# Causal attention with q/k normalisation, then a gated int-weight feed-forward

A Trainium2 kernel in raw Bass, and a series of changes to it. Each change is traced through the code, then its result is given.

The kernel runs three phases, `project`, `attend` and `finish`, over 4096 tokens in eight chunks of 512. In `project` the PE multiplies high and low float32r parts, DVE and Pool normalise the q and k rows, the PE turns them, and ACT and DVE split the turned rows into `part_hi` and `part_lo`, which SP stores to DRAM. Squared rows, summed per head by matmuls with `select`, give a bound that picks the attention branch through `keep["flags"]`. `attend` accumulates scores, sums and context per group of four heads, and `finish` applies the output projection, the normalisations and the feed-forward. The engines run their own streams, and counting semaphores with starting credits order every reuse of a slot or a PSUM bank within a phase.

## The inputs

The reference program's inputs, by name, type and shape:

~~~text
L0_attn_x: float32 [1, 4096, 512]
L0_attn_Wqkv: float32 [512, 1536]
L0_attn_q_ln_scale: float32 [512]
L0_attn_k_ln_scale: float32 [512]
L0_attn_out_W: float32 [512, 512]
L0_ffn_gate_w: int32 [2048, 512]
L0_ffn_gate_scale: float32 [2048]
L0_ffn_up_w: int32 [2048, 512]
L0_ffn_up_scale: float32 [2048]
L0_ffn_down_w: int32 [512, 2048]
L0_ffn_down_scale: float32 [512]
~~~

## The kernel

This version passes the check below. Parts that the changes do not touch are left out, as marked.

~~~python
from contextlib import ExitStack
import concourse.bass as bass
from concourse import mybir
F32 = mybir.dt.float32
F32R = mybir.dt.float32r
BF16 = mybir.dt.bfloat16
I32 = mybir.dt.int32
ALU = mybir.AluOpType
ACT = mybir.ActivationFunctionType
AX = mybir.AxisListType
P = 128
KIB = 1024
S = 4096
D = 512
HEADS = 16
HD = D // HEADS
INNER = 2048
CH = 512
NCH = S // CH
ST = CH // P
DC = D // P
HG = P // HD
NG = HEADS // HG
IC = INNER // P
KB = S // P
QK_EPS = 1e-6
LN_EPS = 1e-5
ZERO_POINT = 128.0
BOUND = 60.0
WHOLE = 4096.0
ROWS = 3 * HD + 2
AHEAD = 3
# ... lines 33 to 43 left out
def one_load(sp, dr, keep, j, s):
    sp.dma_start(keep["keys"][3 * HD:ROWS, j, :, :].bitcast(F32), dr["one_rows"].rearrange("a (h s) -> a h s", h=HG)).then_inc(s, 16)
def query_load(sp, dr, keep, g, ch, b, s):
    for r, src in enumerate(("q_hi", "q_hi", "q_lo")):
# ... lines 48 to 53 left out
def value_load(sp, dr, to, g, j, s):
    sp.dma_start(to, dr["v"].rearrange("(b p) (g d) -> p b g d", p=P, d=P)[:, j * ST:(j + 1) * ST, bass.ds(g, 1), :]
                 .rearrange("p b g d -> p b (g d)")).then_inc(s, 16)
HALF = 2
HC = HALF * P
FRONT = 7
BLOCKS = 3 * IC // ST
def ctx_load(sp, dr, keep, n, h):
    sp.dma_start(keep["cp_lo"][:, h, :, :].bitcast(F32),
                 dr["ctx"].rearrange("(g r) s -> r g s", r=P)[:, :, bass.ds(n * CH + h * HC, HC)]).then_inc(keep["ctx_in"][h], 16)
def x_load(sp, io, keep, n, h):
    sp.dma_start(keep["x_res"][:, h, :, :], io["x"].rearrange("(m t p) d -> m p t d", t=HALF, p=P)[bass.ds(n * 2 + h, 1)]
                 .rearrange("m p t d -> (m p) t d")).then_inc(keep["x_res_in"][h], 16)
def inv_load(sp, dr, keep, n):
    for h in range(HG):
        sp.dma_start(keep["y_raw"][h * HD:(h + 1) * HD, :, :],
                     dr["inverse"].rearrange("n (g h) s -> n h g s", h=HG)[bass.ds(n, 1), h, :, :]
                     .to_broadcast([HD, NG, CH])).then_inc(keep["inv_ready"], 16)
def weight_load(sp, dr, keep, to, j):
    sp.dma_start(to.bitcast(F32), dr["wq"].rearrange("(b t) p d -> b p t d", t=ST)[j]).then_inc(keep["weights_in"][j], 16)
def store_chunk(sp, dr, keep, g, ch):
    sp.wait_ge(keep["sums_taken"], NCH * g + ch + 2)
    sp.nop(nofuse=True)
    sp.dma_start(dr["sums"].rearrange("n (g h) s -> n g h s", h=HG)[ch, bass.ds(g, 1), :, :]
                 .rearrange("g h s -> (g h) s"), keep["sums_out"][0:P:HD, ch % 2, :]).then_inc(keep["ctx_stored"][ch % 2], 16)
    sp.wait_ge(keep["ctx_taken"], NCH * g + ch + 2)
    sp.nop(nofuse=True)
    sp.dma_start(dr["ctx"].rearrange("(g r) s -> g r s", r=P)[bass.ds(g, 1), :, ch * CH:(ch + 1) * CH]
                 .rearrange("g r s -> (g r) s"), keep["ctx_out"][:, ch % 2, :]).then_inc(keep["ctx_stored"][ch % 2], 16)
def context(dve, keep, n, h):
# ... lines 84 to 86 left out
    if h == 0:
        dve.wait_ge(keep["inv_ready"], 16 * HG * n + 16 * HG)
    scaled = keep["y_raw"][:, :, h * HC:(h + 1) * HC]
    dve.tensor_tensor(scaled, cp_lo[:, h, :, :].bitcast(F32), scaled, ALU.mult).then_inc(keep["c_scaled"], 1)
    dve.wait_ge(keep["c_scaled"], k + 1)
    dve.tensor_copy(cp_hi[:, h, :, :], scaled).then_inc(keep["c_high"], 1)
    dve.wait_ge(keep["c_high"], k + 1)
    dve.tensor_tensor(cp_lo[:, h, :, :], scaled, cp_hi[:, h, :, :].bitcast(F32), ALU.subtract).then_inc(keep["c_ready"], 1)
def project(nc, io, dr, keep):
    ACCS = 4
    NU, NJ = 3 * ST, 2 * DC
    WT = 3 * IC // NCH
    usual = [(st, m) for st in range(ST) for m in range(3)]
    final = [(st, m) for st in range(ST) for m in range(2)] + [(st, 2) for st in range(ST)]
    x_parts = {0: (0,), 1: (1, 2), 2: (3,)}
    def plan(before, after):
        units = usual if after else final
        jobs = [[] for _ in units]
        if before:
            for i in range(NJ):
                jobs[2 + i if after else 1 + i * 6 // (NJ - 1)].append((False, i))
        if not after:
            for i in range(NJ):
                jobs[8 + i // 2].append((True, i))
        return list(zip(units, jobs))
    with ExitStack() as c:
        sb = lambda n, s, d=F32: c.enter_context(nc.sbuf_tensor(n, s, d))
        at = lambda n, s, offset, d=F32: nc.alloc_sbuf_tensor_at(n, s, d, offset=offset)
        sem = lambda n: c.enter_context(nc.semaphore(n))
# ... lines 116 to 119 left out
        x_lo = at("x_lo", [P, 2, DC, CH], keys_at + 48 * KIB, F32R)
        ow_raw = at("ow_raw", [P, NG, D], queries_at)
        wq_int = at("wq_int", [P, 2, D], queries_at + 8 * KIB, I32)
        wq_f = at("wq_f", [P, 2, D], queries_at + 12 * KIB)
        part_hi = at("part_hi", [P, 4, CH], queries_at + 16 * KIB, F32R)
        w_hi = sb("w_hi", [P, DC, 3 * D], F32R)
        w_lo = sb("w_lo", [P, DC, 3 * D], F32R)
        normed = sb("normed_qk", [P, 2, 2, ST, D])
        part_lo = at("part_lo", [P, 4, CH], keep["cp_hi_at"], F32R)
        squares = sb("squares", [P, 2, CH], BF16)
        ow_hi, ow_lo = keep["ow_hi"], keep["ow_lo"]
        v_out = sb("v_out", [P, 2, D])
        ident = sb("ident", [P, P])
        select = sb("select", [P, DC, P], BF16)
        stats = sb("stats", [P, 6])
        mv = sb("mv", [P, 2, 2])
        veps = sb("veps", [P, 2])
        rstd = sb("rstd", [P, 2])
        minus_half = sb("minus_half", [P, 1])
        quarter = sb("quarter", [P, DC])
        scales = sb("scales", [P, 2, DC])
        mix = sb("mix", [P, DC])
        mix_root = sb("mix_root", [P, DC])
        norm_max = sb("norm_max", [P, 2, NCH])
        norm_top = sb("norm_top", [P, 2])
        check = sb("check", [P, 2])
        check_top = sb("check_top", [1, 2])
        limits = sb("limits", [1, 2])
        flag_f = sb("flag_f", [1, 2])
        zeros = sb("zeros", [P, 2 * HEADS * S // P // 4])
        one_fill = sb("one_fill", [2 * HG, CH])
        whole = keep["whole"]
        turn = [c.enter_context(nc.psum_tensor(f"turn{i}", [P, 512], F32)) for i in range(2)]
        acc = [c.enter_context(nc.psum_tensor(f"acc{i}", [P, 512], F32)) for i in range(ACCS)]
        norms = [c.enter_context(nc.psum_tensor(f"norms_{n}", [P, 512], F32)) for n in "qk"]
        x_in = [sem(f"x_in{dc}") for dc in range(DC)]
        x_high = sem("x_high")
        x_low = sem("x_low")
        wqkv_in = [keep["weights_in"][3 * dc:3 * dc + 3] for dc in range(DC)]
        w_high_done = sem("w_high_done")
        w_low_done = sem("w_low_done")
        ident_ready = sem("ident_ready")
        scales_ready = sem("scales_ready")
        dconst = sem("dconst")
        scales_in = sem("scales_in")
        turned = sem("turned")
        high_done = sem("high_done")
        low_done = sem("low_done")
# ... lines 168 to 190 left out
        def _(sp):
            def load_x(n, dc):
                sp.dma_start(x_raw[:, dc, :], xs[dc][:, bass.ds(n * CH, CH)]).then_inc(x_in[dc], 16)
            for dc in range(DC):
                load_x(0, dc)
                for m in range(3):
                    cols = slice(m * D, (m + 1) * D)
                    sp.dma_start(w_raw[:, dc, cols], io["wqkv"][dc * P:(dc + 1) * P, cols]).then_inc(wqkv_in[dc][m], 16)
            sp.dma_start(scales[:, 0, :], io["q_scale"]).then_inc(scales_in, 16)
            sp.dma_start(scales[:, 1, :], io["k_scale"]).then_inc(scales_in, 16)
            sp.wait_ge(dconst, 1)
            for u in range(4):
                sp.dma_start(dr["shift"].rearrange("a h (p u s) -> u (a h p) s", u=4, p=4)[u], zeros[:]).then_inc(zero_stored, 16)
            sp.dma_start(dr["one_rows"].rearrange("a (h s) -> (a h) s", h=HG), one_fill[:]).then_inc(zero_stored, 16)
            sp.dma_start(ow_raw[:], io["out_w"].rearrange("(g r) e -> r g e", r=P)).then_inc(ow_in, 16)
            for s_, k in ((parts_stored, 32), (v_stored, 16), (wq_stored, 16)):
                for one in s_:
# ... lines 208 to 216 left out
            def body(n, c, par, before, after, half):
                for dc in range(DC if after else 0):
                    sp.wait_ge(x_low, DC * n + dc + 1)
                    sp.nop(nofuse=True)
                    load_x(n + 1, dc)
                for u, ((st, m), jobs) in enumerate(plan(before, after)):
                    if m == 2:
                        sp.wait_ge(v_taken, ST * n + st + 1)
                        sp.nop(nofuse=True)
                        sp.dma_start(dr["v"].rearrange("(t p) d -> t p d", p=P)[bass.ds(n * ST + st, 1)].rearrange("t p d -> (t p) d"),
                                     v_out[:, st % 2, :]).then_inc(v_stored[st % 2], 16)
                    for own, i in jobs:
                        o = n if own else c
                        sp.wait_ge(high_done, NJ * o + i + 1 + 2)
                        sp.nop(nofuse=True)
                        sp.wait_ge(low_done, NJ * o + i + 1 + 2)
                        sp.nop(nofuse=True)
                        g = i % DC
                        for part, to in ((part_hi, ("q_hi", "k_hi")), (part_lo, ("q_lo", "k_lo"))):
                            sp.dma_start(dr[to[i // DC]][g * P:(g + 1) * P, bass.ds(o * CH, CH)], part[:, i % 4, :].bitcast(F32))\
                               .then_inc(parts_stored[i % 4], 16)
                    if u % 2 == 0:
                        e = u // 2
                        sp.wait_ge(floated, WT * n + e + 1)
                        sp.nop(nofuse=True)
                        store_float(n, e)
                        if after or e + 2 < WT:
                            load_int(n, e + 2)
                    if not after and u in (1, 3, 5):
                        ahead(u // 2)
            def ahead(j):
                if j == 0:
                    sp.wait_ge(w_low_done, 3 * DC)
                    sp.nop(nofuse=True)
                    sp.wait_ge(zero_stored, 80)
                    sp.nop(nofuse=True)
                    for one in parts_stored:
# ... lines 254 to 267 left out
        def _(pool):
# ... lines 269 to 272 left out
            pool.wait_ge(dconst, 4)
            pool.tensor_tensor(mix_root[:], mix[:], quarter[:], ALU.pow).then_inc(scales_ready, 1)
            def root(n, st, i):
                pool.wait_ge(var_ready, 2 * ST * n + 2 * st + i + 1)
# ... lines 277 to 288 left out
        def _(pe):
# ... lines 290 to 316 left out
            def job(o, par, i):
                pe.wait_ge(high_done, NJ * o + i + 1)
                pe.wait_ge(low_done, NJ * o + i + 1)
                pe.wait_ge(qk_normed, 2 * ST * o + 2 * ST)
                for st in range(ST):
                    g = i % DC
                    ins = pe.transpose(turn[i % 2][:, st * P:(st + 1) * P], normed[:, par, i // DC, st, g * P:(g + 1) * P], ident[:])
                ins.then_inc(turned, 1)
            def norm(o, i):
                pe.wait_ge(sq_ready, NJ * o + i + 1)
                if i % DC == 0:
                    pe.wait_ge(norms_read, 2 * o + i // DC + 1)
                g = i % DC
                pe.matmul(norms[i // DC][:], select[:, g, :], squares[:, i % 2, :],
                          start=g == 0, stop=g == DC - 1).then_inc(norms_done, 1)
            def body(n, c, par, before, after, half):
                steps = plan(before, after)
                units = [x for x, _ in steps]
                due = []
                for u, (_, jobs) in enumerate(steps):
                    if before or u >= 3:
                        unit(n, c, par, units, u)
                    elif u == 0:
                        for dc in range(DC):
                            pe.wait_ge(x_low, dc + 1)
                            for m in range(3):
                                pe.wait_ge(w_low_done, 3 * dc + m + 1)
                                ins = product(acc[m], par, 0, m, dc)
                                if dc == DC - 1:
                                    ins.then_inc(acc_full, 1)
                    for own, i in jobs:
                        o = n if own else c
                        job(o, par if own else 1 - par, i)
                        if len(due) > 1:
                            norm(*due.pop(0))
                        due.append((o, i))
                    if not jobs and due:
                        norm(*due.pop(0))
                while due:
                    norm(*due.pop(0))
            pe.wait_ge(ident_ready, 1)
            pe.wait_ge(dconst, 3)
            over_chunks(pe, body)
            pe.wait_ge(high_done, NJ * NCH + 2)
            pe.wait_ge(low_done, NJ * NCH + 2)
            pe.wait_ge(fin, 3)
            for k in range(2):
# ... lines 364 to 366 left out
        def _(act):
            def high_x(n, par, dc):
                act.wait_ge(x_in[dc], 16 * n + 16)
                act.activation(x_hi[:, par, dc, :], x_raw[:, dc, :], ACT.Copy).then_inc(x_high, 1)
            for dc in range(DC):
                high_x(0, 0, dc)
                for m in range(3):
                    cols = slice(m * D, (m + 1) * D)
                    act.wait_ge(wqkv_in[dc][m], 16)
                    act.activation(w_hi[:, dc, cols], w_raw[:, dc, cols], ACT.Copy).then_inc(w_high_done, 1)
            act.wait_ge(scales_ready, 2)
            act.sem_inc(norms_done, 2)
            def high(o, i):
                act.wait_ge(turned, NJ * o + i + 1)
                b = turn[i % 2]
                act.wait_ge(parts_stored[i % 4], 64 * o + 32 * (i // 4) + 32)
                act.wait_ge(norms_done, NJ * o + i + 1)
                g = i % DC
                act.activation(squares[:, i % 2, :], b[:], ACT.Square, scale=mix_root[:, g:g + 1]).then_inc(sq_ready, 1)
                act.activation(part_hi[:, i % 4, :], b[:], ACT.Copy, scale=scales[:, i // DC, g:g + 1]).then_inc(high_done, 1)
            def take_v(n, u, st):
                act.wait_ge(acc_full, NU * n + u + 1)
                act.wait_ge(v_stored[st % 2], 32 * n + 16 * (st // 2) + 16)
                act.activation(v_out[:, st % 2, :], acc[u % ACCS][:], ACT.Copy).then_inc(v_taken, 1)
            def turn_float(n, e):
                b = e % 2
                act.wait_ge(int_in[b], 16 * (WT // 2) * n + 16 * (e // 2) + 16)
                act.wait_ge(wq_stored[b], 16 * (WT // 2) * n + 16 * (e // 2) + 16)
                act.wait_ge(whole_done, WT * n + e + 1)
                act.activation(wq_f[:, b, :], wq_int[:, b, :], ACT.Copy, bias=-ZERO_POINT).then_inc(floated, 1)
            def body(n, c, par, before, after, half):
                for u, ((st, m), jobs) in enumerate(plan(before, after)):
                    if not before and u == 4:
                        act.wait_ge(ow_in, 16)
                        act.activation(ow_hi[:], ow_raw[:], ACT.Copy).then_inc(ow_high, 1)
                    if m == 1 and after and st in x_parts:
                        if before and st == 0:
                            act.wait_ge(acc_full, NU * n)
                        for dc in x_parts[st]:
                            high_x(n + 1, 1 - par, dc)
                    if m == 2:
                        take_v(n, u, st)
                    for own, i in jobs:
                        high(n if own else c, i)
                    if u % 2 == 0:
                        turn_float(n, u // 2)
            over_chunks(act, body)
        @block.vector
        def _(dve):
            dve.memset(whole[:], 0.0).then_inc(whole_done, 2)
            dve.memset(minus_half[:], -0.5)
            dve.memset(quarter[:], 0.25)
            dve.memset(limits[:, 0:1], BOUND * BOUND)
            dve.memset(limits[:, 1:2], WHOLE)
            dve.memset(one_fill[:], 1.0)
            dve.memset(zeros[:], 0.0).then_inc(dconst, 1)
            dve.memset(select[:], 0.0).then_inc(dconst, 1)
            dve.wait_ge(dconst, 2)
            for g in range(DC):
                for h in range(HG):
                    ins = dve.memset(select[h * HD:(h + 1) * HD, g, g * HD + h:g * HD + h + 1], 1.0)
            ins.then_inc(dconst, 1)
            def low_x(n, par, dc):
                dve.wait_ge(x_high, DC * n + dc + 1)
                dve.tensor_tensor(x_lo[:, par, dc, :], x_raw[:, dc, :], x_hi[:, par, dc, :].bitcast(F32), ALU.subtract).then_inc(x_low, 1)
            for dc in range(DC):
                low_x(0, 0, dc)
                for m in range(3):
                    cols = slice(m * D, (m + 1) * D)
                    dve.wait_ge(w_high_done, 3 * dc + m + 1)
                    dve.tensor_tensor(w_lo[:, dc, cols], w_raw[:, dc, cols], w_hi[:, dc, cols].bitcast(F32), ALU.subtract)\
# ... lines 438 to 441 left out
            dve.wait_ge(vstat, 1)
            dve.tensor_scalar(mix_root[:], mix[:], root_hd, None, ALU.mult).then_inc(vstat, 1)
            dve.wait_ge(vstat, 2)
            dve.tensor_tensor(mix[:], mix_root[:], mix_root[:], ALU.mult).then_inc(dconst, 1)
            dve.tensor_scalar(scales[:, 0, :], scales[:, 0, :], root_hd, None, ALU.mult).then_inc(scales_ready, 1)
            dve.sem_inc(norms_read, 2)
            def low(o, i):
                g = i % DC
                dve.wait_ge(high_done, NJ * o + i + 1 + 2)
                dve.scalar_tensor_tensor(part_lo[:, i % 4, :], turn[i % 2][:], scales[:, i // DC, g:g + 1],
                                         part_hi[:, i % 4, :].bitcast(F32), ALU.mult, ALU.subtract).then_inc(low_done, 1)
# ... lines 453 to 457 left out
                dve.nop(nofuse=True)
                dve.bn_aggr(mv[:, i, :], stats[:]).then_inc(vstat, 1)
                dve.wait_ge(vstat, 4 * ST * n + k + 2)
                dve.tensor_scalar(veps[:, i:i + 1], mv[:, i, 1:2], QK_EPS, None, ALU.add).then_inc(var_ready, 1)
            def apply(n, par, u, st, i):
                dve.wait_ge(rstd_ready, 2 * ST * n + 2 * st + i + 1)
                dve.tensor_scalar(normed[:, par, i, st, :], acc[u % ACCS][:], mv[:, i, 0:1], rstd[:, i:i + 1],
                                  ALU.subtract, ALU.mult).then_inc(qk_normed, 1)
            def top(o, i):
                dve.wait_ge(norms_done, NJ * o + DC * (i + 1) + 2)
                dve.tensor_reduce(norm_max[:, i, bass.ds(o, 1)], norms[i][:], AX.X, ALU.max).then_inc(norms_read, 1)
            def widest(n, e):
                dve.wait_ge(floated, WT * n + e + 1)
                dve.tensor_reduce(whole[:, bass.ds(n * WT + e, 1)], wq_f[:, e % 2, :], AX.X, ALU.max, apply_absolute_value=True).then_inc(whole_done, 1)
            def body(n, c, par, before, after, half):
                steps = plan(before, after)
                waiting = []
                tops = []
                for u, ((st, m), jobs) in enumerate(steps):
                    if m < 2:
                        measure(n, u, st, m)
                    for w in waiting:
                        apply(*w)
                    waiting = [(n, par, u, st, m)] if m < 2 else []
                    if m == 2 and after and st in x_parts:
                        for dc in x_parts[st]:
                            low_x(n + 1, 1 - par, dc)
                    for t in tops:
                        if t[2] <= u:
                            top(*t[:2])
                    tops = [t for t in tops if t[2] > u]
                    for own, i in jobs:
                        low(n if own else c, i)
                        if i % DC == DC - 1:
                            tops.append((n if own else c, i // DC, u + 3))
                    if u % 2:
                        widest(n, u // 2)
                for t in tops:
                    top(*t[:2])
            over_chunks(dve, body)
            dve.wait_ge(whole_done, 2 + WT * NCH)
            dve.tensor_reduce(check[:, 1:2], whole[:], AX.X, ALU.max).then_inc(fin, 1)
            dve.wait_ge(norms_read, 2 + 2 * NCH)
            dve.tensor_reduce(norm_top[:], norm_max[:], AX.X, ALU.max).then_inc(fin, 1)
            dve.wait_ge(fin, 2)
            dve.tensor_tensor(check[:, 0:1], norm_top[:, 0:1], norm_top[:, 1:2], ALU.mult).then_inc(fin, 1)
            dve.wait_ge(check_turned, 1)
            dve.tensor_reduce(check_top[:], turn[0][0:1, 0:2 * P].rearrange("a (k p) -> a k p", k=2), AX.X, ALU.max).then_inc(fin, 1)
            dve.wait_ge(fin, 4)
            dve.tensor_tensor(flag_f[:], check_top[:], limits[:], ALU.is_gt).then_inc(fin, 1)
            dve.wait_ge(fin, 5)
            dve.tensor_copy(keep["flags"][0:1, 0:2], flag_f[:]).then_inc(fin, 1)
def attend(nc, io, dr, keep):
    LAG = 3
    TOTAL_LAG = 3
    PB = 6
    RING = 3
    RUN_FROM, RUN_TO = 4, 3
    PE_SUMS = 11
    steps = []
    for ch in range(NCH):
        short, full = list(range(ST * ch, ST * (ch + 1))), list(range(ST * ch))
        while short or full:
            steps += [(ch, q.pop(0)) for q in (short, full) if q]
    NS = len(steps)
# ... lines 523 to 527 left out
    Q_CREDIT = 2 * (NS - last[q_chunks[0][-1]])
    V_CREDIT = NS - first[NCH - 1]
    A_CREDIT = PB
    def cut(t):
        ch, kb = steps[t]
        return max(0, kb - ST * ch) * P
    def diagonal(t):
        return steps[t][1] >= ST * steps[t][0]
    def place(t):
        return t - first[steps[t][0]]
    late = [t for t in range(NS) if not diagonal(t) and place(t) >= 2 * ST]
    pe_sums = {late[(2 * i + 1) * len(late) // (2 * PE_SUMS)] for i in range(PE_SUMS)}
    def by_pe(t):
        return t in pe_sums
    adds = [t for t in range(NS) if not by_pe(t)]
    NA = len(adds)
    assert NS % PB == 0 and 2 * NS % RING == 0
    NM = sum(diagonal(t) for t in range(NS))
    def adds_before(t):
        return adds_before(t + NS) - NA if t < 0 else sum(a < t for a in adds)
    def masks_before(t):
        return sum(diagonal(x) for x in range(t))
# ... lines 550 to 555 left out
    with ExitStack() as c:
        sb = lambda n, s, d=F32: c.enter_context(nc.sbuf_tensor(n, s, d))
        sem = lambda n: c.enter_context(nc.semaphore(n))
# ... lines 559 to 564 left out
        FLAT = HG * CH // P
        flat = sb("flat", [P, FLAT])
        flat_inv = sb("flat_inv", [P, FLAT])
        score = [c.enter_context(nc.psum_tensor(f"score{i}", [P, 2, CH], F32)) for i in range(RING)]
        ctx = c.enter_context(nc.psum_tensor("ctx_acc", [P, CH], F32))
        sums = c.enter_context(nc.psum_tensor("sums_acc", [P, CH], F32))
# ... lines 571 to 585 left out
        g_scored = sem("g_scored")
        g_copied = sem("g_copied")
        g_masked = sem("g_masked")
        g_read = sem("g_read")
        g_top = sem("g_top")
        g_turned = sem("g_turned")
        g_split = sem("g_split")
        g_out = sem("g_out")
        g_ident = sem("g_ident")
        block = c.enter_context(nc.Block())
        units = [(ch, h, qt, kc) for ch in range(NCH) for h in range(HG) for qt in range(ST) for kc in range(ch + 1)]
        NU = len(units)
        edges = [u for u, (ch, _, _, kc) in enumerate(units) if kc == ch]
        g_copy = total[:, 0, 0:2, :]
        g_part = total[:, 1, 0, 0:NCH]
        g_max = total[:, 1, 1, 0:P]
        g_idt = total[:, 1, 2, 0:P]
        g_hi = probs[:, 0, 0, 0:P].bitcast(F32R)
        g_lo = probs[:, 0, 1, 0:P].bitcast(F32R)
        g_full = probs[:, 0, 2, 0:P]
        def value(kb):
            return keep["first_values"][:, kb, :] if kb < ST else values[:, kb - ST, :]
        @block.sync
        def _(sp):
# ... lines 610 to 615 left out
            with sp.If(general):
# ... lines 617 to 622 left out
                with sp.Fori(0, NG) as g:
# ... lines 624 to 627 left out
                    for ch in range(NCH):
                        done = [u for u, x in enumerate(units) if x[0] < ch]
                        if ch:
                            sp.wait_ge(g_scored, NU * g + len(done))
                            sp.nop(nofuse=True)
                        query_load(sp, dr, keep, g, ch, 0, g_in)
# ... lines 634 to 697 left out
            group(0, None)
            sp.dma_start(keep["gate_scale"][:], io["gate_scale"]).then_inc(keep["small_in"], 16)
            sp.dma_start(keep["up_scale"][:], io["up_scale"]).then_inc(keep["small_in"], 16)
            sp.dma_start(keep["whole"][:], io["down_scale"].rearrange("(a h) -> a h", a=1).to_broadcast([P, D]))\
              .then_inc(keep["small_in"], 16)
# ... lines 703 to 716 left out
        def _(pool):
            general = pool.value_load(keep["flags"][0:1, 0:1], min_val=0, max_val=1)
            with pool.If(general):
# ... lines 720 to 725 left out
                with pool.Fori(0, NG) as g:
                    for e, u in enumerate(edges):
                        qt = units[u][2]
                        pool.wait_ge(g_copied, len(edges) * g + e + 1)
                        pool.nop(nofuse=True)
                        pool.affine_select(out=g_copy[:, e % 2, :], in_=g_copy[:, e % 2, :], compare_op=ALU.is_ge,
                                           fill=-3.0e38, base=qt * P, pattern=[[-1, CH]], channel_multiplier=1)\
                            .then_inc(g_masked, 1)
            for g in range(NG):
                for t in range(NS):
                    if diagonal(t):
# ... lines 737 to 739 left out
                        pool.affine_select(out=view, in_=view, compare_op=ALU.is_ge, fill=0.0, base=0,
                                           pattern=[[0, HG], [1, P]], channel_multiplier=-1).then_inc(masked, 1)
        @block.tensor
        def _(pe):
            general = pe.value_load(keep["flags"][0:1, 0:1], min_val=0, max_val=1)
            with pe.If(general):
                pe.sem_inc(g_read, 2)
                with pe.Fori(0, NG) as g:
# ... lines 748 to 753 left out
                    pe.wait_ge(g_ident, 2)
                    pe.wait_ge(g_top, len(edges) * (g + 1))
                    pe.transpose(score[2][:, 0, 0:P], g_max, g_idt).then_inc(g_turned, 1)
                    pe.wait_ge(g_split, g + 2)
# ... lines 758 to 762 left out
            def scores(g, u):
                t, p = divmod(u, 2)
                ch, kb = steps[t]
                if p == 0 and t in first:
                    mine = q_chunks[q_buffer[ch]]
                    pe.wait_ge(q_in[q_buffer[ch]], 64 * len(mine) * g + 64 * (mine.index(ch) + 1))
                if p == 0 and kb == ST * ch:
                    pe.wait_ge(k_in[ch], 48 * g + 64)
# ... lines 771 to 826 left out
        def _(act):
            general = act.value_load(keep["flags"][0:1, 0:1], min_val=0, max_val=1)
            with act.If(general):
                with act.Fori(0, NG) as g:
                    for e, u in enumerate(edges):
                        act.wait_ge(g_scored, NU * g + u + 1)
                        if e >= 2:
                            act.wait_ge(g_top, len(edges) * g + e - 1)
                        act.activation(g_copy[:, e % 2, :], score[u % 2][:, 0, :], ACT.Copy).then_inc(g_copied, 1)
            act.sem_inc(exped, RING)
# ... lines 837 to 858 left out
        def _(dve):
# ... lines 860 to 862 left out
            with dve.If(general):
                with dve.Fori(0, NG) as g:
                    for u, (ch, h, qt, kc) in enumerate(units):
                        if kc == 0 and u:
                            dve.wait_ge(g_top, len(edges) * g + sum(x < u for x in edges))
                        if kc < ch:
                            dve.wait_ge(g_scored, NU * g + u + 1)
                            dve.tensor_reduce(g_part[:, kc:kc + 1], score[u % 2][:, 0, :], AX.X, ALU.max).then_inc(g_read, 1)
                        else:
                            e = edges.index(u)
                            dve.wait_ge(g_masked, len(edges) * g + e + 1)
                            dve.tensor_reduce(g_part[:, kc:kc + 1], g_copy[:, e % 2, :], AX.X, ALU.max).then_inc(g_read, 1)
                            dve.wait_ge(g_read, NU * g + u + 1 + 2)
# ... lines 876 to 889 left out
            def take_sums(g, ch):
                dve.wait_ge(totaled, NCH * g + ch + 1 + 2)
                dve.wait_ge(ctx_stored[ch % 2], 32 * (NCH // 2) * g + 32 * (ch // 2) + 32)
                dve.tensor_copy(sums_out[:, ch % 2, :], sums[:]).then_inc(sums_taken, 1)
# ... lines 894 to 911 left out
                    if t == first[NCH - 1] + 2 * ST:
                        dve.wait_ge(flat_in, 16 * g + 16)
                        dve.wait_ge(inverse_stored, 16 * g + 16)
                        dve.reciprocal(flat_inv[:], flat[:]).then_inc(inverted, 1)
                    if t - TOTAL_LAG - 1 in last:
                        take_sums(g, last.index(t - TOTAL_LAG - 1))
                    elif g and t == TOTAL_LAG:
                        take_sums(g - 1, NCH - 1)
            take_sums(NG - 1, NCH - 1)
def finish(nc, io, dr, keep):
    full = [("ic", i) for i in range(9)] + [("o", 0), ("ic", 9), ("ic", 10), ("o", 1), ("ic", 11), ("ic", 12), ("ic", 13),
                                            ("t", 0), ("ic", 14), ("t", 1), ("ic", 15)]
    short = [x for x in full if x[0] == "ic"]
    NJ, NHEAD = len(full), HALF
    FREE = 2
    with ExitStack() as c:
        sb = lambda n, s, d=F32: c.enter_context(nc.sbuf_tensor(n, s, d))
        sem = lambda n: c.enter_context(nc.semaphore(n))
        at = lambda n, s, offset, d=F32: nc.alloc_sbuf_tensor_at(n, s, d, offset=offset)
# ... lines 931 to 951 left out
        slot = [[c.enter_context(nc.psum_tensor(f"slot{s}{b}", [P, CH], F32)) for b in range(2)] for s in range(2)]
        y = [c.enter_context(nc.psum_tensor(f"y{st}", [P, D], F32)) for st in range(ST)]
# ... lines 954 to 978 left out
        y_taken = sem("y_taken")
        y_scaled = sem("y_scaled")
        out_stored = [sem(f"out_stored{b}") for b in range(2)]
        summed = [sem(f"summed{k}") for k in range(2)]
        measured = [sem(f"measured{k}") for k in range(2)]
        averaged = [sem(f"averaged{k}") for k in range(2)]
        var_ready = [sem(f"var_ready3{k}") for k in range(2)]
        rooted = [sem(f"rooted{k}") for k in range(2)]
        normed = [sem(f"normed{k}") for k in range(2)]
        block = c.enter_context(nc.Block())
        def start(n):
            return NHEAD + NJ * n
        def t_end(n):
            return NHEAD if isinstance(n, int) and n == 0 else start(n - 1) + full.index(("t", 1)) + 1
        def tile_of(xt, par, st):
            return xt[:, par, :, st * P:(st + 1) * P]
        def chunks_of(bank):
            return bank[:].rearrange("p (c r) -> p c r", c=DC)
        def tile(i, k):
            j = 3 * i + k
            return w_front[:, j, :] if j < FRONT * ST else w_back[:, j - FRONT * ST, :]
        FLAT = CH * HEADS // P
        REST = slice(0, FLAT * (NCH - 1))
        def flat_rest(name):
            return dr[name].rearrange("n h (u s) -> (h u) n s", s=FLAT)[:, 1:, :]
# ... lines 1004 to 1018 left out
            def body(n, c, par, before, after, pairs):
                if after:
                    for h in range(2):
                        sp.wait_ge(half_used, HALF * (n + 1) + h + 1)
                        ctx_load(sp, dr, keep, n + 1, h)
                        x_load(sp, io, keep, n + 1, h)
                    if before:
                        sp.wait_ge(summed[1], ST * n)
                    else:
                        sp.wait_ge(inv_stored, 16)
                        sp.wait_ge(c_ready, HALF)
                    sp.nop(nofuse=True)
                    inv_load(sp, dr, keep, n + 1)
                if before:
                    for st in range(ST):
                        store(n - 1, 1 - par, st)
# ... lines 1035 to 1049 left out
            def body(n, c, par, before, after, pairs):
                if before:
                    for st in range(ST):
                        root(1, n - 1, st)
                if after:
                    for st in range(ST):
                        root(0, n + 1, st)
# ... lines 1057 to 1107 left out
            def transpose(j, pos, n, par, p):
                pe.wait_ge(slot_free, j + 1)
                pe.wait_ge(normed[0], ST * n + HALF * p + HALF)
                for q in range(HALF):
                    for dc in range(DC):
                        ins = pe.transpose(slot[pos % 2][q][:, dc * P:(dc + 1) * P],
                                           x1[par][:, HALF * p + q, dc * P:(dc + 1) * P], ident[:])
                ins.then_inc(slot_full, 1)
# ... lines 1116 to 1139 left out
                def body(n, c, par, before, after, pairs):
                    for pos, (kind, i) in enumerate(full if after else short):
                        j = start(n) + pos
                        if kind == "o":
                            project_out(j, pos, n + 1, i)
                        elif kind == "t":
                            transpose(j, pos, n + 1, 1 - par, i)
                        else:
                            gate_up(j, pos, n, par, i, not before)
                            if i:
                                down(n, i - 1, not before)
                            elif before:
                                down(n - 1, IC - 1, False)
# ... lines 1153 to 1165 left out
        def _(act):
            act.wait_ge(small_in, 48)
            def high(j, pos, n, par, p):
                act.wait_ge(slot_full, j + 1)
                for q in range(HALF):
                    act.activation(tile_of(xt_hi, par, HALF * p + q), chunks_of(slot[pos % 2][q]), ACT.Copy).then_inc(high_ready, 1)
# ... lines 1172 to 1176 left out
            def body(n, c, par, before, after, pairs):
                for pos, (kind, i) in enumerate(full if after else short):
                    j = start(n) + pos
                    if before and pos == 1:
                        take_y(n - 1)
                    if kind == "t":
                        high(j, pos, n + 1, 1 - par, i)
                    elif kind == "ic":
                        act.wait_ge(slot_full, j + 1)
                        act.wait_ge(h_ready, IC * n + i + 1)
                        act.activation(hidden[:, i % 2, :], slot[pos % 2][0][:], ACT.Silu,
                                       scale=gate_scale[:, i:i + 1]).then_inc(gated, 1)
            for st in range(ST):
                act.wait_ge(slot_full if st % HALF else head_turned, st // HALF + 1)
# ... lines 1191 to 1196 left out
            for st in range(ST):
                rows = x1[1][:, st, :]
                act.wait_ge(shifted, st + 1)
                act.activation(rows, rows, ACT.Identity, bias=less_mean[:, st:st + 1], scale=rstd[:, 1, st:st + 1]).then_inc(normed[1], 1)
        @block.vector
        def _(dve):
# ... lines 1203 to 1207 left out
            def norm_begin(k, n, par, st, eps):
                rows = x1[par][:, st, :]
                at = ST * n + st + 1
                dve.wait_ge(summed[k], at)
                dve.bn_stats(stats[:, k, :], rows).then_inc(measured[k], 1)
                dve.wait_ge(measured[k], at)
                dve.nop(nofuse=True)
                dve.bn_aggr(mv[:, k, st, :], stats[:, k, :]).then_inc(averaged[k], 1)
                dve.wait_ge(averaged[k], at)
                dve.tensor_scalar(veps[:, k, st:st + 1], mv[:, k, st, 1:2], eps, None, ALU.add).then_inc(var_ready[k], 1)
            def norm_end(k, n, par, st):
# ... lines 1219 to 1260 left out
            def body(n, c, par, before, after, pairs):
                waiting = []
                for pos, (kind, i) in enumerate(full if after else short):
                    j = start(n) + pos
                    if kind == "o":
                        if not before and i == 0:
                            dve.wait_ge(inv_stored, 16)
                        residual(j, pos, n + 1, 1 - par, i, 16 * ST * (pairs + par + 1))
                        waiting += [(0, n + 1, 1 - par, i * HALF + q) for q in range(HALF)]
                    elif kind == "t":
                        low(j, pos, n + 1, 1 - par, i)
                    else:
                        make_hidden(j, pos, n, i)
                        for w in waiting:
                            norm_end(*w)
                        waiting = []
                        if before and 1 <= i <= ST:
                            add_y(n - 1, 1 - par, i - 1)
                            waiting = [(1, n - 1, 1 - par, i - 1)]
                        if after and i in (7, 9):
                            context(dve, keep, n + 1, i // 9)
# ... lines 1282 to 1287 left out
            def head_context(st):
                h, rows = st // HALF, slice(st % HALF * P, (st % HALF + 1) * P)
                dve.wait_ge(keep["ctx_in"][h], 16)
                dve.wait_ge(keep["inv_ready"], 16 * HG)
                scaled = y_raw[:, :, st * P:(st + 1) * P]
                dve.tensor_tensor(scaled, cp_lo[:, h, :, rows].bitcast(F32), scaled, ALU.mult).then_inc(head_scaled, 1)
# ... lines 1294 to 1327 left out
NAMES = ["L0_attn_x", "L0_attn_Wqkv", "L0_attn_q_ln_scale", "L0_attn_k_ln_scale", "L0_attn_out_W",
         "L0_ffn_gate_w", "L0_ffn_gate_scale", "L0_ffn_up_w", "L0_ffn_up_scale", "L0_ffn_down_w",
         "L0_ffn_down_scale"]
def build(nc, io):
    def scratch(name, shape, dt):
        return nc.dram_tensor(name, shape, dt, kind="Internal").ap()
# ... lines 1334 to 1343 left out
    with ExitStack() as c:
        sb = lambda n, s, d: c.enter_context(nc.sbuf_tensor(n, s, d))
        sem = lambda n: c.enter_context(nc.semaphore(n))
# ... lines 1347 to 1361 left out
        with ExitStack() as both:
            keep["keys"] = both.enter_context(nc.sbuf_tensor("keys", [P, NCH, HG, CH], F32R))
            keep["queries"] = both.enter_context(nc.sbuf_tensor("queries", [P, 3, HG, CH], F32R))
            keep["first_values"] = both.enter_context(nc.sbuf_tensor("first_values", [P, ST, P], F32))
            keep["cp_hi"] = both.enter_context(nc.sbuf_tensor("cp_hi", [P, HALF, NG, HC], F32R))
# ... lines 1367 to 1370 left out
            keep["y_raw"] = at("y_raw", [P, ST, D], keys_at + 56 * KIB)
            keep["cp_lo"] = at("cp_lo", [P, HALF, NG, HC], queries_at, F32R)
            keep["x_res"] = at("x_res", [P, HALF, HALF, D], queries_at + 8 * KIB)
            project(nc, io, dr, keep)
            late_at = (nc.sbuf_base + 31) // 32 * 32
            with ExitStack() as last:
                keep["ctx_out"] = last.enter_context(nc.sbuf_tensor("ctx_out", [P, 2, CH], F32))
                keep["sums_out"] = last.enter_context(nc.sbuf_tensor("sums_out", [P, 2, CH], F32))
                keep["x1_late"] = at("x1_late", [P, ST, D], late_at)
                attend(nc, io, dr, keep)
                finish(nc, io, dr, keep)
def kernel(**inputs):
    import numpy as np
    import concourse.bacc as bacc
    from concourse.bass_utils import run_bass_kernel_spmd
    x, wqkv, q_scale, k_scale, out_w, gate_w, gate_scale, up_w, up_scale, down_w, down_scale = (
        np.asarray(inputs[n]) for n in NAMES)
    x = x.reshape(S, D)
    gate, up = (w.reshape(IC, P, DC, P).transpose(0, 3, 2, 1).reshape(IC, 1, P, D) for w in (gate_w, up_w))
    down = down_w.T.reshape(IC, 1, P, D)
    laid = {
        "x": x, "x_t": x.T, "wqkv": wqkv, "out_w": out_w, "down_scale": down_scale,
        "q_scale": q_scale.reshape(DC, P).T, "k_scale": k_scale.reshape(DC, P).T,
        "gate_scale": gate_scale.reshape(IC, P).T, "up_scale": up_scale.reshape(IC, P).T,
        "wq": np.concatenate([gate, up, down], axis=1).reshape(3 * IC, P, D),
    }
    nc = bacc.Bacc("TRN2", target_bir_lowering=False, num_devices=1)
    arrays, io = {}, {}
    for name, a in laid.items():
        a = np.ascontiguousarray(a)
        arrays[f"in_{name}"] = a
        io[name] = nc.dram_tensor(f"in_{name}", a.shape, mybir.dt.from_np(a.dtype), kind="ExternalInput").ap()
    io["out"] = nc.dram_tensor("out_y", (S, D), F32, kind="ExternalOutput").ap()
    build(nc, io)
    r = run_bass_kernel_spmd(nc, [arrays], core_ids=[0])
    return r.results[0]["out_y"].reshape(1, S, D)
~~~

## The check

Each version is built for the chip and then run in the instruction-level simulator with its race detector on. The run must end, and the outputs must be finite and agree with the reference within bounds. A version can fail by a data race (a PSUM bank conflict among them), a semaphore race, a deadlock, NaN or inf, wrong values, a read of memory that it has not written, or a refusal by the build. The simulator fills memory that was never written with NaN and refuses most reads of bytes that still belong to an earlier tile.

## Change 1, to the kernel above

~~~diff
--- before.py
+++ after.py
@@ -94,6 +94,7 @@
     dve.tensor_tensor(cp_lo[:, h, :, :], scaled, cp_hi[:, h, :, :].bitcast(F32), ALU.subtract).then_inc(keep["c_ready"], 1)
 def project(nc, io, dr, keep):
     ACCS = 4
+    SQUARES = 6
     NU, NJ = 3 * ST, 2 * DC
     WT = 3 * IC // NCH
     usual = [(st, m) for st in range(ST) for m in range(3)]
@@ -126,11 +127,10 @@
         w_lo = sb("w_lo", [P, DC, 3 * D], F32R)
         normed = sb("normed_qk", [P, 2, 2, ST, D])
         part_lo = at("part_lo", [P, 4, CH], keep["cp_hi_at"], F32R)
-        squares = sb("squares", [P, 2, CH], BF16)
         ow_hi, ow_lo = keep["ow_hi"], keep["ow_lo"]
         v_out = sb("v_out", [P, 2, D])
         ident = sb("ident", [P, P])
-        select = sb("select", [P, DC, P], BF16)
+        select = sb("select", [P, HD], BF16)
         stats = sb("stats", [P, 6])
         mv = sb("mv", [P, 2, 2])
         veps = sb("veps", [P, 2])
@@ -146,8 +146,11 @@
         check_top = sb("check_top", [1, 2])
         limits = sb("limits", [1, 2])
         flag_f = sb("flag_f", [1, 2])
+        fill_at = (nc.sbuf_base + 31) // 32 * 32
         zeros = sb("zeros", [P, 2 * HEADS * S // P // 4])
         one_fill = sb("one_fill", [2 * HG, CH])
+        sb("squares_end", [P, (SQUARES * CH // 2 - 3 * CH // 2)])
+        squares = at("squares", [P, SQUARES, CH], fill_at, BF16)
         whole = keep["whole"]
         turn = [c.enter_context(nc.psum_tensor(f"turn{i}", [P, 512], F32)) for i in range(2)]
         acc = [c.enter_context(nc.psum_tensor(f"acc{i}", [P, 512], F32)) for i in range(ACCS)]
@@ -323,12 +326,12 @@
                     ins = pe.transpose(turn[i % 2][:, st * P:(st + 1) * P], normed[:, par, i // DC, st, g * P:(g + 1) * P], ident[:])
                 ins.then_inc(turned, 1)
             def norm(o, i):
-                pe.wait_ge(sq_ready, NJ * o + i + 1)
-                if i % DC == 0:
-                    pe.wait_ge(norms_read, 2 * o + i // DC + 1)
-                g = i % DC
-                pe.matmul(norms[i // DC][:], select[:, g, :], squares[:, i % 2, :],
-                          start=g == 0, stop=g == DC - 1).then_inc(norms_done, 1)
+                pe.wait_ge(sq_ready, NJ * o + DC * i + DC)
+                pe.wait_ge(norms_read, 2 * o + i + 1)
+                for g in range(DC):
+                    own = slice(g * HD, (g + 1) * HD)
+                    ins = pe.matmul(norms[i][own, :], select[:], squares[:, (DC * i + g) % SQUARES, :], start=True, stop=True)
+                ins.then_inc(norms_done, 1)
             def body(n, c, par, before, after, half):
                 steps = plan(before, after)
                 units = [x for x, _ in steps]
@@ -347,9 +350,10 @@
                     for own, i in jobs:
                         o = n if own else c
                         job(o, par if own else 1 - par, i)
-                        if len(due) > 1:
+                        if due:
                             norm(*due.pop(0))
-                        due.append((o, i))
+                        if i % DC == DC - 1:
+                            due.append((o, i // DC))
                     if not jobs and due:
                         norm(*due.pop(0))
                 while due:
@@ -375,14 +379,15 @@
                     act.wait_ge(wqkv_in[dc][m], 16)
                     act.activation(w_hi[:, dc, cols], w_raw[:, dc, cols], ACT.Copy).then_inc(w_high_done, 1)
             act.wait_ge(scales_ready, 2)
+            act.wait_ge(zero_stored, 80)
             act.sem_inc(norms_done, 2)
             def high(o, i):
                 act.wait_ge(turned, NJ * o + i + 1)
                 b = turn[i % 2]
                 act.wait_ge(parts_stored[i % 4], 64 * o + 32 * (i // 4) + 32)
-                act.wait_ge(norms_done, NJ * o + i + 1)
+                act.wait_ge(norms_done, 2 * o + 2 + (i >= SQUARES))
                 g = i % DC
-                act.activation(squares[:, i % 2, :], b[:], ACT.Square, scale=mix_root[:, g:g + 1]).then_inc(sq_ready, 1)
+                act.activation(squares[:, i % SQUARES, :], b[:], ACT.Square, scale=mix_root[:, g:g + 1]).then_inc(sq_ready, 1)
                 act.activation(part_hi[:, i % 4, :], b[:], ACT.Copy, scale=scales[:, i // DC, g:g + 1]).then_inc(high_done, 1)
             def take_v(n, u, st):
                 act.wait_ge(acc_full, NU * n + u + 1)
@@ -422,9 +427,8 @@
             dve.memset(zeros[:], 0.0).then_inc(dconst, 1)
             dve.memset(select[:], 0.0).then_inc(dconst, 1)
             dve.wait_ge(dconst, 2)
-            for g in range(DC):
-                for h in range(HG):
-                    ins = dve.memset(select[h * HD:(h + 1) * HD, g, g * HD + h:g * HD + h + 1], 1.0)
+            for h in range(HG):
+                ins = dve.memset(select[h * HD:(h + 1) * HD, h:h + 1], 1.0)
             ins.then_inc(dconst, 1)
             def low_x(n, par, dc):
                 dve.wait_ge(x_high, DC * n + dc + 1)
@@ -464,7 +468,7 @@
                 dve.tensor_scalar(normed[:, par, i, st, :], acc[u % ACCS][:], mv[:, i, 0:1], rstd[:, i:i + 1],
                                   ALU.subtract, ALU.mult).then_inc(qk_normed, 1)
             def top(o, i):
-                dve.wait_ge(norms_done, NJ * o + DC * (i + 1) + 2)
+                dve.wait_ge(norms_done, 2 * o + i + 1 + 2)
                 dve.tensor_reduce(norm_max[:, i, bass.ds(o, 1)], norms[i][:], AX.X, ALU.max).then_inc(norms_read, 1)
             def widest(n, e):
                 dve.wait_ge(floated, WT * n + e + 1)
~~~

The change gives `squares` six slots laid over `zeros` and `one_fill`, narrows `select` to `HD` columns, and lets `norm` issue four matmuls per group of `DC` jobs with one increment of `norms_done`. Two things are to be checked: whether the waits on `norms_done` in `high` keep each `squares` slot until its matmul has read it, and whether `zeros` and `one_fill` are stored before `squares` overwrites their bytes.

`high` puts job `i` in slot `i % 6`; `norm` reads slots 0 to 3 for group 0, then 4, 5, 0, 1. `norms_done` starts at 2 and gains one on each group's fourth matmul; the Trainium skill's TensorE page has matmuls complete in program order. Jobs 0 to 5 wait for `2 * o + 2`, both groups of every earlier chunk. Jobs 6 and 7, back in slots 0 and 1, wait for one more, group 0 of their own chunk. That group is issued after `job(o, 4)` and needs `sq_ready` through job 3, and none of jobs 0 to 3 waits beyond `2 * o + 2`. Its wait on `norms_read`, which starts at 2, asks at most for `top(o - 1, 0)`, which DVE calls before chunk `o`'s jobs. Every slot is read before reuse and no circle closes.

`zeros`, `one_fill` and `squares_end` take 1024 + 2048 + 3072 bytes, the 6144 of `squares`. Five stores read the first two and add 16 each to `zero_stored`, waiting only for `dconst` at 1. ACT waits for all 80 before its first `high`, the writer of `squares`. By the skill's DMA page the full count means the transfers have landed, so the overlay follows the last read.

Verdict: it passes the check.

Result: the version passed the check.

## Change 2, on top of change 1

~~~diff
--- before.py
+++ after.py
@@ -385,9 +385,9 @@
                 act.wait_ge(turned, NJ * o + i + 1)
                 b = turn[i % 2]
                 act.wait_ge(parts_stored[i % 4], 64 * o + 32 * (i // 4) + 32)
-                act.wait_ge(norms_done, 2 * o + 2 + (i >= SQUARES))
+                act.wait_ge(norms_done, NJ * o + i + 1)
                 g = i % DC
-                act.activation(squares[:, i % SQUARES, :], b[:], ACT.Square, scale=mix_root[:, g:g + 1]).then_inc(sq_ready, 1)
+                act.activation(squares[:, i % 2, :], b[:], ACT.Square, scale=mix_root[:, g:g + 1]).then_inc(sq_ready, 1)
                 act.activation(part_hi[:, i % 4, :], b[:], ACT.Copy, scale=scales[:, i // DC, g:g + 1]).then_inc(high_done, 1)
             def take_v(n, u, st):
                 act.wait_ge(acc_full, NU * n + u + 1)
~~~

The change makes `high` write `squares` at slot `i % 2` and wait for `norms_done` at `NJ * o + i + 1`, while `norm` keeps its grouped form. Two things are to be checked: whether the slots that `high` writes are those that `norm` reads through `(DC * i + g) % SQUARES`, and whether `norms_done` can reach the count that `high` awaits before `norm` needs that job's `sq_ready`.

`high` now writes slots 0 and 1 only. `norm` reads slots 0 to 3 for group 0 and 4, 5, 0, 1 for group 1, so the squares of jobs 2 to 5 are not where they are read. Slots 3 to 5 lie over `squares_end`, which `high` no longer fills. That is a fault of data, but it is met only when a `norm` matmul issues.

`norms_done` starts at 2 and gains one per group of four jobs. In chunk 0, `high` awaits 1, 2 and 3 for jobs 0, 1 and 2, so two jobs pass and ACT stops at job 2. On the PE, group 0 enters `due` after `job(0, 3)`, and its `norm` is called after `job(0, 4)`.

`job(0, 4)` waits for `high_done` at 5. That counter carries a credit of two, since the PE's closing wait is 66 for 64 calls, so jobs 0 and 1 bring it to 4. The fifth count needs job 2 on ACT, job 2 needs `norms_done` at 3, and that count stands behind `job(0, 4)`. Neither engine moves.

Verdict: it deadlocks.

Result: the version deadlocked.

~~~text
DeadlockException: Deadlock detected!
simulate(): machine quiescent with 9 timeline(s) still parked — deadlock:
  Core 0: PE waits for ACT, ACT waits for PE.
  The program has branches, so an instruction said to be still to come may never run.
  Core 0: PE is stuck at I-1182 (EventSemaphore, just before kernel.py:326): high_done (Sem166) is 4 and must be >= 5. ACT I-2000 (Activation, kernel.py:391) adds 1 on each pass of its loop, and ACT is stuck in that loop at I-2023; 31 more instructions would add to it.
  Core 0: ACT is stuck at I-2023 (Activation, kernel.py:390): norms_done (Sem175) is 2 and must be >= 3. PE I-1196 (Matmult, kernel.py:333) would add 1, but comes 9 instructions after I-1182, where PE is stuck; 7 more instructions would add to it.
[cut]
~~~

## Change 3, to the kernel above

~~~diff
--- before.py
+++ after.py
@@ -347,9 +347,10 @@
                     for own, i in jobs:
                         o = n if own else c
                         job(o, par if own else 1 - par, i)
-                        if len(due) > 1:
+                        if due:
                             norm(*due.pop(0))
-                        due.append((o, i))
+                        if i % DC == DC - 1:
+                            due.append((o, i // DC))
                     if not jobs and due:
                         norm(*due.pop(0))
                 while due:
@@ -375,6 +376,7 @@
                     act.wait_ge(wqkv_in[dc][m], 16)
                     act.activation(w_hi[:, dc, cols], w_raw[:, dc, cols], ACT.Copy).then_inc(w_high_done, 1)
             act.wait_ge(scales_ready, 2)
+            act.wait_ge(zero_stored, 80)
             act.sem_inc(norms_done, 2)
             def high(o, i):
                 act.wait_ge(turned, NJ * o + i + 1)
@@ -507,7 +509,7 @@
             dve.tensor_tensor(flag_f[:], check_top[:], limits[:], ALU.is_gt).then_inc(fin, 1)
             dve.wait_ge(fin, 5)
             dve.tensor_copy(keep["flags"][0:1, 0:2], flag_f[:]).then_inc(fin, 1)
-def attend(nc, io, dr, keep):
+def attend(nc, io, dr, keep, block):
     LAG = 3
     TOTAL_LAG = 3
     PB = 6
@@ -592,7 +594,6 @@
         g_split = sem("g_split")
         g_out = sem("g_out")
         g_ident = sem("g_ident")
-        block = c.enter_context(nc.Block())
         units = [(ch, h, qt, kc) for ch in range(NCH) for h in range(HG) for qt in range(ST) for kc in range(ch + 1)]
         NU = len(units)
         edges = [u for u, (ch, _, _, kc) in enumerate(units) if kc == ch]
@@ -918,7 +919,7 @@
                     elif g and t == TOTAL_LAG:
                         take_sums(g - 1, NCH - 1)
             take_sums(NG - 1, NCH - 1)
-def finish(nc, io, dr, keep):
+def finish(nc, io, dr, keep, block):
     full = [("ic", i) for i in range(9)] + [("o", 0), ("ic", 9), ("ic", 10), ("o", 1), ("ic", 11), ("ic", 12), ("ic", 13),
                                             ("t", 0), ("ic", 14), ("t", 1), ("ic", 15)]
     short = [x for x in full if x[0] == "ic"]
@@ -985,7 +986,6 @@
         var_ready = [sem(f"var_ready3{k}") for k in range(2)]
         rooted = [sem(f"rooted{k}") for k in range(2)]
         normed = [sem(f"normed{k}") for k in range(2)]
-        block = c.enter_context(nc.Block())
         def start(n):
             return NHEAD + NJ * n
         def t_end(n):
@@ -1377,8 +1377,9 @@
                 keep["ctx_out"] = last.enter_context(nc.sbuf_tensor("ctx_out", [P, 2, CH], F32))
                 keep["sums_out"] = last.enter_context(nc.sbuf_tensor("sums_out", [P, 2, CH], F32))
                 keep["x1_late"] = at("x1_late", [P, ST, D], late_at)
-                attend(nc, io, dr, keep)
-                finish(nc, io, dr, keep)
+                with nc.Block() as block:
+                    attend(nc, io, dr, keep, block)
+                    finish(nc, io, dr, keep, block)
 def kernel(**inputs):
     import numpy as np
     import concourse.bacc as bacc
~~~

The change queues one `norm` call per `DC` jobs with the group index, adds a wait on `zero_stored`, and builds `attend` and `finish` in one shared `nc.Block()`. Two things are to be checked: whether the calls to `norm` bring `norms_done` to the counts that `high` and `top` await, and whether memory that `finish` takes over from `attend` is no longer in use by any engine.

`due` receives `(o, i // DC)` only at `i` = 3 and 7, while `norm` still issues one matmul and adds one to `norms_done`. A chunk adds 2, whereas `high` still awaits `NJ * o + i + 1` and `top` awaits 6 and 10 in chunk 0. The counter starts at 2, so jobs 0 and 1 pass and ACT stops at job 2, which needs 3. The first `norm` is called after `job(0, 4)`, which waits for `high_done` at 5. With its credit of two, jobs 0 and 1 bring `high_done` to 4, and the fifth count is job 2's. ACT waits for the PE and the PE for ACT.

Behind this lies a wrong result: `norm(o, 1)` takes `select[:, 1, :]` into `norms[0]`, and `norms[1]` is never written. No such matmul issues.

`attend` fills eight PSUM banks with `score`, `ctx` and `sums`, and `finish` takes eight for `slot` and `y`; one block leaves that hand-over to semaphores. Both engines stop in `project`, which comes first, so the hand-over is not reached.

Verdict: it deadlocks.

Result: the version deadlocked.

~~~text
DeadlockException: Deadlock detected!
simulate(): machine quiescent with 9 timeline(s) still parked — deadlock:
  Core 0: ACT waits for PE, PE waits for ACT.
  The program has branches, so an instruction said to be still to come may never run.
  Core 0: ACT is stuck at I-1990 (Activation, kernel.py:387): norms_done (Sem175) is 2 and must be >= 3. PE I-1192 (Matmult, kernel.py:330) would add 1, but comes 6 instructions after I-1181, where PE is stuck; 7 more instructions would add to it.
  Core 0: PE is stuck at I-1181 (EventSemaphore, just before kernel.py:323): high_done (Sem166) is 4 and must be >= 5. ACT I-1967 (Activation, kernel.py:388) adds 1 on each pass of its loop, and ACT is stuck in that loop at I-1990; 31 more instructions would add to it.
[cut]
~~~
